# A change to a kernel

A Trainium2 kernel in raw Bass. Each change is traced through the code before it is run; then its result is given, and at the end why.

## The inputs

The reference program's inputs, by name, type and shape:

~~~text
x: float32 [8, 256, 128]
ctx_1024: float32 [8, 1601, 128]
mask_BxS2_bf0: bool [8, 1601]
g_xattn: float32 [1]
g_ffn: float32 [1]
L0_xattn_Wq: float32 [128, 1024]
L0_xattn_bq: float32 [1024]
L0_xattn_Wk: float32 [128, 1024]
L0_xattn_bk: float32 [1024]
L0_xattn_Wv: float32 [128, 1024]
L0_xattn_bv: float32 [1024]
L0_xattn_Wo: float32 [1024, 128]
L0_xattn_bo: float32 [128]
L0_ffn_W1: float32 [8, 128, 512]
L0_ffn_b1: float32 [8, 512]
L0_ffn_W2: float32 [8, 512, 128]
L0_ffn_b2: float32 [8, 128]
L0_ffn_Wr: float32 [128, 8]
L0_ffn_br: float32 [8]
~~~

## The kernel

This version passes the check below. Parts that the changes do not touch are left out, as marked.

~~~python
import concourse.bass as bass
from concourse import mybir
from contextlib import ExitStack
fp32 = mybir.dt.float32
bf16 = mybir.dt.bfloat16
i32 = mybir.dt.int32
u32 = mybir.dt.uint32
u8 = mybir.dt.uint8
ALU = mybir.AluOpType
ACT = mybir.ActivationFunctionType
AX = mybir.AxisListType
P = 128
B, S, D = 8, 256, 128
SK = 1601
H, DK = 16, 64
E, F = 8, 512
QT = S // P
NT = B * QT
PAIRS = H // 2
FC = F // P
W3 = 3 * P
AHEAD = 3
SLOTS = 8
TSLOTS = 4
SCALE = DK ** -0.5
MASKED = -1e30 / SCALE
FLOOR = 5e29
EPS = 1e-5
RS_MAGIC = float(0x5F3759DF)
TAIL = SK - (SK // P) * P
FULL = SK // P
CAP = B * S + 3 * P
PADS = QT + 1
PADROW = E * CAP
ROW = 2 * D + 1
MT = (B * S + E * (P - 1)) // P
RING = 8
EARLY = ((B - 1) * S - E * (P - 1) + P - 1) // P
TURNS = (MT - EARLY) // RING
NTILES = MT + 1
assert (MT - EARLY) % RING == 0 and NTILES % RING == 0
SP_PADS = 2
POOL_SUMS = 6
NOBODY = 1 << 20
class Count:
    def __init__(self, engine, sem):
        self.engine, self.sem, self.base, self.n = engine, sem, 0, 0
    def up(self, instruction):
        instruction.then_inc(self.sem, 1)
        self.n += 1
    def wait(self):
        self.engine.wait_ge(self.sem, self.base + self.n)
    def enter(self, turn, each):
        self.fixed, self.base, self.n, self.each = self.base + self.n, self.base + self.n + turn * each, 0, each
    def leave(self, turns):
        assert self.n == self.each, (self.n, self.each)
        self.base, self.n = self.fixed + turns * self.each, 0
def settle(engine):
    engine.nop(nofuse=True)
def wait(engine, sem, value):
    if not isinstance(value, int) or value > 0:
        engine.wait_ge(sem, value)
def flamingo_layer(nc, x, ctx_in, mask, g_attn, g_ffn, wq, bq, wk, bk, wv, bv, wo, bo, w1, b1, w2, b2, wr, br, out):
    ctx = ExitStack()
    with ctx:
        def sb(name, shape, dt=fp32):
            return ctx.enter_context(nc.sbuf_tensor(name, shape, dt))
        def pb(name):
            return ctx.enter_context(nc.psum_tensor(name, [P, 512], fp32))
        def sem(name):
            return ctx.enter_context(nc.semaphore(name))
        sorted_rows = nc.dram_tensor("sorted_rows", (PADROW + P, ROW), fp32, kind="Internal").ap()
# ... lines 73 to 96 left out
        mean_y = sb("mean_y", [B, D])
# ... lines 98 to 102 left out
        SEL_AT = W2_AT + FC * D
        PACK = SEL_AT + P
# ... lines 105 to 108 left out
        NB = 3 * PAIRS + E * FC
# ... lines 110 to 122 left out
        before = sb("before", [P, P], bf16)
# ... lines 124 to 126 left out
        CTXR = 4
        ctx_ring = sb("ctx_ring", [P, CTXR, FULL, D])
        tail_ring = sb("tail_ring", [P, CTXR, D])
        ctx_mean = sb("ctx_mean", [P, B])
# ... lines 131 to 194 left out
        ps_w = pb("ps_w")
# ... lines 196 to 198 left out
        ps_mean = ps_w[:, 0:B]
        ps_u = ps_w[:, 0:PAIRS * B]
        ps_y = ps_w[0:B, S:S + D]
        kv_banks, q_banks = [ps_t[0], ps_t[1], ps_o], [ps_qk, ps_v, ps_w]
# ... lines 203 to 209 left out
        ld_wq, ld_wk, ld_wv, ld_wo = sem("ld_wq"), sem("ld_wk"), sem("ld_wv"), sem("ld_wo")
# ... lines 211 to 215 left out
        pool_chain, dve_chain = sem("pool_chain"), sem("dve_chain")
# ... lines 217 to 233 left out
        csum_ready, late_csum_ready, mean_done, mean_kept = (sem("csum_ready"), sem("late_csum_ready"), sem("mean_done"),
                                                               sem("mean_kept"))
        u_done, u_kept, y_done, y_kept = sem("u_done"), sem("u_kept"), sem("y_done"), sem("y_kept")
# ... lines 237 to 242 left out
        tile_loaded = [sem(f"tile_loaded{r}") for r in range(RING)]
# ... lines 244 to 250 left out
        def _(sp):
# ... lines 252 to 261 left out
            sp.dma_start(bias_rows[3 * PAIRS:NB, :], b1.rearrange("e (c p) -> (e c) p", p=P)).then_inc(ld_bias, 16)
            sp.dma_start(wv_s[:, :], wv).then_inc(ld_wv, 16)
            sp.dma_start(wq_s[:, :], wq).then_inc(ld_wq, 16)
            sp.dma_start(mask_all[:, :, :], mask[:, 0:S].partition_broadcast(P)).then_inc(ld_mask, 16)
# ... lines 266 to 276 left out
            for b in range(B):
                r = b % CTXR
                wait(sp, mean_done, b - CTXR + 1)
                sp.dma_start(ctx_ring[:, r], ctx_in[b, 0:FULL * P, :].rearrange("(p j) d -> p j d", p=P)
                             ).then_inc(ld_ring[r], 16)
# ... lines 282 to 294 left out
            for k in range(EARLY):
                at = sp.value_load(tile_row[0:1, k:k + 1], min_val=0, max_val=PADROW)
                if k == 0:
                    sp.wait_ge(scattered, 16 * (NT - QT))
                sp.dma_start(tile_in[:, k], sorted_rows[bass.ds(at, P), :]).then_inc(tile_loaded[k], 16)
            sp.wait_ge(table_ready, 1)
            for k in range(EARLY, RING):
                at = sp.value_load(tile_row[0:1, k:k + 1], min_val=0, max_val=PADROW)
                if k == EARLY:
                    sp.wait_ge(scattered, 16 * NT)
                sp.dma_start(tile_in[:, k], sorted_rows[bass.ds(at, P), :]).then_inc(tile_loaded[k], 16)
            with sp.Fori(1, NTILES // RING) as i:
                for r in range(RING):
                    at = sp.value_load(tile_row[0:1, bass.ds(i * RING + r, 1)], min_val=0, max_val=PADROW)
                    sp.wait_ge(out_stored[r], i * 16)
                    sp.dma_start(tile_in[:, r], sorted_rows[bass.ds(at, P), :]).then_inc(tile_loaded[r], 16)
        @block.gpsimd
        def _(pool):
# ... lines 313 to 318 left out
            q_v = q_pad[:, :, :].rearrange("p (n two) s -> p n two s", two=2)
            pool.wait_ge(ident_ready, 1)
            g.memset(q_v[DK:P, :, 0, :], 0.0).then_inc(even_zero, 1)
            pool.wait_ge(even_zero, 1)
            n.up(g.memset(causal[:, :], 0.0))
            n.up(g.memset(ones_b[:, :], 1.0))
# ... lines 325 to 357 left out
            def normalise(p, h, slot):
                if h == 0:
                    pool.wait_ge(inv_ready, p + 1)
                g.tensor_tensor(prob[:, slot, 0:P], prob[:, slot, 0:P],
                                row_inv[:, slot, 0:1].to_broadcast([P, P]), ALU.mult).then_inc(prob_ready, 1)
                g.tensor_tensor(prob[:, slot, P:W3], prob[:, slot, P:W3],
                                row_inv[:, slot, 1:2].to_broadcast([P, S]), ALU.mult).then_inc(prob_ready, 1)
            def sum_context(b):
                r = b % CTXR
                pool.wait_ge(ld_ring[r], 32 * (b // CTXR + 1))
                n.up(g.tensor_tensor(ctx_ring[:, r, 0:6, :], ctx_ring[:, r, 0:6, :], ctx_ring[:, r, 6:12, :], ALU.add))
                n.wait()
                g.tensor_tensor(ctx_ring[:, r, 0:3, :], ctx_ring[:, r, 0:3, :], ctx_ring[:, r, 3:6, :], ALU.add
                                ).then_inc(csum_ready, 1)
            def residual_of(b):
                wait(pool, x2_ready, 2 * b)
                pool.wait_ge(ld_x[1], 16)
                g.tensor_tensor(residual[:, :, :], x_nat[:, bass.ds(b * QT, QT), :],
                                tg_bo[:, None, :].to_broadcast([P, QT, D]), ALU.add).then_inc(residual_ready, 1)
            def scatter(b):
                pool.wait_ge(slots_ready, b + 1)
                settle(pool)
                for t in range(QT):
                    g.indirect_dma_start(out=sorted_rows[:, :],
                                         out_offset=bass.IndirectOffsetOnAxis(ap=slot_i[:, t:t + 1], axis=0),
                                         in_=rows[:, t, :], in_offset=None).then_inc(scattered, 16)
            def batch(b, first=False, last=False):
                for j in range(PAIRS):
                    if not (last and j >= PAIRS - AHEAD):
                        for h in range(2):
                            normalise(8 * b + j + AHEAD, h, (2 * (j + AHEAD) + h) % SLOTS)
                    if j == 1:
                        if first:
                            pool.wait_ge(tgbo_ready, 1)
                        residual_of(b)
                    if j == 7 and not first:
                        scatter(b - 1)
                    if first and j + 2 < POOL_SUMS:
                        sum_context(j + 2)
            for j in range(AHEAD):
                for h in range(2):
                    normalise(j, h, 2 * j + h)
            pool.wait_ge(tg_ready, 1)
            g.tensor_scalar(tg_bo[:, :], bo_all[:, :], tg[:, 0:1], None, ALU.mult).then_inc(tgbo_ready, 1)
            sum_context(0)
            sum_context(1)
            batch(0, first=True)
            with pool.Fori(1, B - 1) as b:
                batch(b)
            batch(B - 1, last=True)
            pool.wait_ge(pad_ready, 1)
            pool.wait_ge(tile_loaded[1], 16)
            for e in range(SP_PADS, E):
                at = pool.value_load(pad_at[0:1, e:e + 1], min_val=0, max_val=PADROW - PADS * P)
                pool.dma_start(sorted_rows[bass.ds(at, PADS * P), :].rearrange("(p t) n -> p t n", p=P),
                               pad_rows[:, :, :]).then_inc(pool_padded, 16)
            out_rows = out.rearrange("b s d -> (b s) d")
            def store(tile, r):
                pool.wait_ge(out_ready, tile + 1)
                settle(pool)
                g.indirect_dma_start(
                    out=out_rows, out_offset=bass.IndirectOffsetOnAxis(
                        ap=tile_in[:, r, 2 * D:ROW].bitcast(i32), axis=0),
                    in_=tile_out[:, r, :], in_offset=None, bounds_check=B * S - 1, oob_is_err=False
                ).then_inc(out_stored[r], 16)
            pool.wait_ge(padded, 16 * (SP_PADS + 1))
            pool.wait_ge(pool_padded, 16 * (E - SP_PADS))
            scatter(B - 1)
            for tile in range(EARLY):
                store(tile, tile)
            with pool.Fori(0, TURNS) as i:
                for r in range(RING):
                    store(i * RING + EARLY + r, (EARLY + r) % RING)
            for r in range(RING):
                pool.wait_ge(out_stored[r], 16 * (TURNS + (r < EARLY)))
        @block.scalar
        def _(act):
            s = nc.scalar
            def context_now(b):
                act.wait_ge(ld_c[1], 16 * (B - 1))
                wait(act, inT_done, b)
                s.activation(ctx_now[:, :, :], ctx_nat[:, bass.ds(b * QT, QT), :], ACT.Copy
                             ).then_inc(ctxnow_ready, 1)
            def keep_inT(b):
                act.wait_ge(inT_done, b + 1)
                s.activation(in_T[:, :], ps_qk[:, :], ACT.Copy).then_inc(inT_ready, 1)
            def keep_q(p, j, bank):
                act.wait_ge(qk_done, p + 1)
                s.activation(q_pad[0:DK, 2 * j, :], bank[0:DK, 0:S], ACT.Identity,
                             bias=bias_T[0:DK, j:j + 1]).then_inc(qk_kept, 1)
            def keep_k(j, keys):
                s.activation(k_T[:, j, :], keys, ACT.Identity,
                             bias=bias_T[:, PAIRS + j:PAIRS + j + 1]).then_inc(qk_kept, 1)
            def keep_qk(p, j):
                keep_q(p, j, ps_qk)
                act.wait_ge(qodd_kept, p + 1)
                keep_k(j, ps_qk[:, S:2 * S])
            def keep_oT(b, p, j):
                act.wait_ge(pv_done, p + 1)
                wait(act, wo_done, b)
                s.activation(o_T[:, j, :], ps_o[:, 0:S], ACT.Identity,
                             bias=bias_T[:, 2 * PAIRS + j:2 * PAIRS + j + 1]).then_inc(oT_kept, 1)
            def keep_v(p, j, values=ps_v[:, 0:S]):
                act.wait_ge(v_done, p + 1)
                s.activation(v_nat[:, :, j * P:(j + 1) * P],
                             values.rearrange("p (t n) -> p t n", t=QT), ACT.Copy).then_inc(v_kept, 1)
            def exponential(p, h, slot):
                head = 2 * p + h
                act.wait_ge(max_ready, 2 * head + 2)
                wait(act, probT_done, head + 1 - SLOTS)
                for t, (lo, hi) in enumerate(((0, P), (P, W3))):
                    s.activation(prob[:, slot, lo:hi], masked[:, slot % 2, lo:hi], ACT.Exp,
                                 bias=neg_max[:, slot, t:t + 1], scale=-1.0,
                                 accum_out=row_sum[:, slot, t:t + 1]).then_inc(exp_done, 1)
            def keep_x2T(b):
                act.wait_ge(x2T_done, b + 1)
                s.activation(x2_T[:, :], ps_w[:, S:2 * S], ACT.Copy).then_inc(x2T_kept, 1)
            def batch(b, first=False, last=False):
                for j in range(PAIRS):
                    if j == 0 and not last:
                        context_now(b + 1)
                    if j == 4 and not first:
                        keep_x2T(b - 1)
                    if not (last and j >= PAIRS - AHEAD):
                        for h in range(2):
                            exponential(8 * b + j + AHEAD, h, (2 * (j + AHEAD) + h) % SLOTS)
                    if not last:
                        if j > 0:
                            keep_qk(8 * (b + 1) + j - 1, j - 1)
                            keep_v(8 * (b + 1) + j - 1, j - 1)
                    if first and j == 6:
                        act.wait_ge(u_done, 1)
                        s.activation(u_T[:, :, :], ps_u.rearrange("p (n b) -> p n b", b=B), ACT.Copy
                                     ).then_inc(u_kept, 1)
                    keep_oT(b, 8 * b + j, j)
                    if j == 0 and not last:
                        keep_inT(b + 1)
                    if first and j == 5:
                        act.wait_ge(mean_done, B)
                        s.activation(ctx_mean[:, :], ps_mean, ACT.Copy).then_inc(mean_kept, 1)
                if not last:
                    keep_qk(8 * (b + 1) + 7, 7)
                    keep_v(8 * (b + 1) + 7, 7)
            act.wait_ge(first_cT_done, 1)
            s.activation(cT, ps_s[0][:, 0:S], ACT.Copy).then_inc(first_cT_ready, 1)
            act.wait_ge(biasT_done, 1)
            s.activation(bias_T[:, :], ps_w[:, 0:NB], ACT.Copy).then_inc(biasT_ready, 1)
            act.wait_ge(biasT_ready, 1)
            for j in range(PAIRS):
                if j == X_AT:
                    act.wait_ge(inT_done, 1)
                    s.activation(xT, ps_s[1][:, 0:S], ACT.Copy).then_inc(inT_ready, 1)
                act.wait_ge(v_done, j + 1)
                keep_k(j, kv_banks[j % 3][:, 0:S])
                keep_v(j, j, kv_banks[j % 3][:, S:2 * S])
            act.wait_ge(ld_small, 16 * 5)
            s.activation(tg[:, :], gates[:, :], ACT.Tanh).then_inc(tg_ready, 1)
            act.wait_ge(even_zero, 1)
            act.wait_ge(odd_zero, 1)
            for j in range(PAIRS):
                keep_q(j, j, q_banks[j % 3])
                if 3 <= j < 3 + AHEAD:
                    for h in range(2):
                        exponential(j - 3, h, 2 * (j - 3) + h)
            batch(0, first=True)
            with act.Fori(1, B - 1) as b:
                batch(b)
            batch(B - 1, last=True)
            def keep_tileT(tile, r):
                act.wait_ge(tileT_done, tile + 1)
                s.activation(tile_T[:, r % 2, :], ps_x[r % 2][:, 0:P], ACT.Copy).then_inc(tileT_kept, 1)
            def keep_hidden(tile, r):
                act.wait_ge(h_done, tile + 1)
                for c in range(FC):
                    s.activation(hidden[:, r % 2, c * P:(c + 1) * P], ps_h[r % 2][:, c * P:(c + 1) * P], ACT.Relu,
                                 bias=w1_now[:, r % 2, B1_AT + c:B1_AT + c + 1]).then_inc(h_kept, 1)
            def expert_of(tile):
                return act.value_load(tile_expert[0:1, tile:tile + 1], min_val=0, max_val=E - 1)
            def early_w1(tile, expert):
                wait(act, h_kept, FC * (tile - 1))
                s.activation(w1_now[:, tile % 2, :], packs[:, bass.ds(expert, 1), 0:W2_AT], ACT.Copy
                             ).then_inc(w1_early, 1)
            act.wait_ge(early_table_ready, 1)
# ... lines 541 to 562 left out
        def _(dve):
            v = nc.vector
            n = Count(dve, dve_chain)
            def inverse_root_step(step, a, y, t, final):
                n.wait()
                if step == 0:
                    n.up(v.tensor_scalar(y.bitcast(i32), a.bitcast(i32), -0.5, RS_MAGIC, ALU.mult, ALU.add))
                elif step % 3 == 1:
                    n.up(v.tensor_tensor(t, y, y, ALU.mult))
                elif step % 3 == 2:
                    n.up(v.scalar_tensor_tensor(out=t, in0=t, scalar=-0.5, in1=a, op0=ALU.mult, op1=ALU.mult))
                else:
                    n.up(v.scalar_tensor_tensor(out=final if step == 9 else y, in0=t, scalar=1.5, in1=y,
                                                op0=ALU.add, op1=ALU.mult))
            def norm_stats(b):
                for t in range(b * QT, (b + 1) * QT):
                    n.up(v.bn_stats(stats[:, t, :], x_nat[:, t, :]))
            def norm_sums(b):
                n.wait()
                for t in range(b * QT, (b + 1) * QT):
                    n.up(v.bn_aggr(mv[:, t, :], stats[:, t, :]))
            def norm_scales(lo, hi, step):
                if step == 0:
                    n.wait()
                    n.up(v.tensor_scalar(rs_a[:, lo:hi], mv[:, lo:hi, 1], EPS, None, ALU.add))
                elif step < 11:
                    inverse_root_step(step - 1, rs_a[:, lo:hi], rs_y[:, lo:hi], rs_t[:, lo:hi], rstd[:, lo:hi])
                else:
                    n.wait()
                    n.up(v.scalar_tensor_tensor(out=nmr[:, lo:hi], in0=mv[:, lo:hi, 0], scalar=-1.0,
                                                in1=rstd[:, lo:hi], op0=ALU.mult, op1=ALU.mult))
            def normalise_x(b):
                wait(dve, inT_done, b)
                for t in range(QT):
                    i = b * QT + t
                    v.tensor_scalar(x_norm[:, t, :], x_nat[:, bass.ds(i, 1), :], rstd[:, bass.ds(i, 1)],
                                    nmr[:, bass.ds(i, 1)], ALU.mult, ALU.add).then_inc(xnorm_ready, 1)
            def mask_of(b):
                for lo, hi, keys in ((0, P, P), (P, W3, S)):
                    n.up(v.scalar_tensor_tensor(out=mask_now[:, lo:hi], in0=mask_all[:, bass.ds(b, 1), 0:keys],
                                                scalar=MASKED, in1=causal[:, lo:hi], op0=ALU.mult, op1=ALU.add))
                n.wait()
            def maximum(p, h, slot):
                head = 2 * p + h
                dve.wait_ge(scores_done, head + 1)
                wait(dve, exp_done, 2 * (head - 1))
                settle(dve)
                for t, (lo, hi) in enumerate(((0, P), (P, W3))):
                    v.tensor_tensor_reduce(out=masked[:, slot % 2, lo:hi], in0=ps_s[slot % 2][:, lo:hi],
                                           in1=mask_now[:, lo:hi], scale=-SCALE, scalar=FLOOR, op0=ALU.add,
                                           op1=ALU.min, accum_out=neg_max[:, slot, t:t + 1]).then_inc(max_ready, 1)
            def fix_sums(p, slot):
                dve.wait_ge(exp_done, 4 * p + 4)
                n.up(v.tensor_scalar(row_fix[:, slot:slot + 2, :], row_sum[:, slot:slot + 2, :], 1e-30, None,
                                     ALU.max))
            def invert_sums(p, slot):
                wait(dve, prob_ready, 4 * (p + 1) - 2 * SLOTS)
                n.wait()
                v.reciprocal(row_inv[:, slot:slot + 2, :], row_fix[:, slot:slot + 2, :]).then_inc(inv_ready, 1)
            def keep_probT(p, h, slot):
                head = 2 * p + h
                dve.wait_ge(probT_done, head + 1)
                wait(dve, pv_done, p - 1)
                v.tensor_copy(prob_T[:, slot % TSLOTS, :], ps_t[slot % 2][:, 0:W3]).then_inc(probT_kept, 1)
            def keep_qodd(p, j, bank=ps_qk):
                dve.wait_ge(qk_done, p + 1)
                v.tensor_scalar(q_pad[DK:P, 2 * j + 1, :], bank[DK:P, 0:S], bias_T[DK:P, j:j + 1], None, ALU.add
                                ).then_inc(qodd_kept, 1)
            def second_norm(b, step, bank=ps_w):
                a, y, t_ = rs_a[:, 0:QT], rs_y[:, 0:QT], rs_t[:, 0:QT]
                if step == 0:
                    dve.wait_ge(wo_done, b + 1)
                    dve.wait_ge(residual_ready, b + 1)
                    wait(dve, scattered, 16 * QT * b)
                    for t in range(QT):
                        v.scalar_tensor_tensor(out=rows[:, t, 0:D], in0=bank[:, t * D:(t + 1) * D],
                                               scalar=tg[:, 0:1], in1=residual[:, t, :], op0=ALU.mult, op1=ALU.add
                                               ).then_inc(x2_ready, 1)
                    n.up(v.tensor_copy(rows[:, :, 2 * D].bitcast(i32), token_ids[:, bass.ds(b * QT, QT)]))
                elif step == 1:
                    dve.wait_ge(x2_ready, 2 * (b + 1))
                    for t in range(QT):
                        n.up(v.bn_stats(stats2[:, t, :], rows[:, t, 0:D]))
                elif step == 2:
                    n.wait()
                    settle(dve)
                    for t in range(QT):
                        n.up(v.bn_aggr(mv2[:, t, :], stats2[:, t, :]))
                elif step == 3:
                    n.wait()
                    n.up(v.tensor_scalar(a, mv2[:, :, 1], EPS, None, ALU.add))
                elif step < 14:
                    inverse_root_step(step - 4, a, y, t_, rstd2[:, :])
                elif step == 14:
                    n.wait()
                    n.up(v.scalar_tensor_tensor(out=nmr2[:, :], in0=mv2[:, :, 0], scalar=-1.0, in1=rstd2[:, :],
                                                op0=ALU.mult, op1=ALU.mult))
                elif step == 15:
                    n.wait()
                    for t in range(QT):
                        v.tensor_scalar(rows[:, t, D:2 * D], rows[:, t, 0:D], rstd2[:, t:t + 1], nmr2[:, t:t + 1],
                                        ALU.mult, ALU.add).then_inc(rows_ready, 1)
# ... lines 665 to 687 left out
            def place(b, step):
# ... lines 689 to 699 left out
                elif step == 3:
                    n.wait()
                    v.tensor_copy(slot_i[:, :], slot_f[:, :]).then_inc(slots_ready, 1)
            def sum_context(b, step):
                r = b % CTXR
                if step == 0:
                    dve.wait_ge(ld_ring[r], 32 * (b // CTXR + 1))
                    n.up(v.tensor_tensor(ctx_ring[:, r, 0:6, :], ctx_ring[:, r, 0:6, :], ctx_ring[:, r, 6:12, :],
                                         ALU.add))
                else:
                    n.wait()
                    v.tensor_tensor(ctx_ring[:, r, 0:3, :], ctx_ring[:, r, 0:3, :], ctx_ring[:, r, 3:6, :], ALU.add
                                    ).then_inc(late_csum_ready, 1)
            def bias_columns(step):
                b1_T = bias_T[:, 3 * PAIRS:NB].rearrange("p (e c) -> p e c", e=E)
                if step == 0:
                    n.up(v.tensor_scalar(relu_b1[:, :, :], b1_T, 0.0, None, ALU.max))
                    v.tensor_copy(packs[:, :, B1_AT:W2_AT], b1_T).then_inc(b1_ready, 1)
                else:
                    n.wait()
                    v.tensor_tensor(relu_col[:, :, :, :], relu_b1[:, :, :, None].to_broadcast([P, E, FC, E]),
                                    eye[:, :, None, :].to_broadcast([P, E, FC, E]), ALU.mult).then_inc(col_ready, 1)
            def tiles_so_far(extra):
                n.up(v.scalar_tensor_tensor(out=count_1[:, :], in0=next_row[0:1, :], scalar=float(extra),
                                            in1=region[0:1, :], op0=ALU.add, op1=ALU.subtract))
                n.wait()
                n.up(v.tensor_tensor(full_c[:, :, :], count_1[:, :, None].to_broadcast([1, E, B * QT]),
                                     steps_f[:, None, :].to_broadcast([1, E, B * QT]), ALU.is_gt))
                n.wait()
                n.up(v.reduce_sum(tiles_e[:, :], full_c[:, :, :], AX.X))
            def passed_by(k0, k1):
                K = k1 - k0
                n.up(v.tensor_tensor(passed[:, 0:K, :], tile_f[:, 0:K, None].to_broadcast([1, K, E]),
                                     tiles_to[:, None, :].to_broadcast([1, K, E]), ALU.is_ge))
            def jumps_of(k0, k1):
                K = k1 - k0
                n.up(v.reduce_sum(tab_f[:, 0, k0:k1], passed[:, 0:K, :], AX.X))
                n.up(v.tensor_tensor(jumped[:, 0:K, :], passed[:, 0:K, :], jump[:, None, :].to_broadcast([1, K, E]),
                                     ALU.mult))
            def expert_and_jump(k0, k1):
                n.up(v.reduce_sum(tab_f[:, 1, k0:k1], jumped[:, 0:k1 - k0, :], AX.X))
                n.up(v.tensor_scalar(tile_expert[:, k0:k1], tab_f[:, 0, k0:k1], float(E - 1), None, ALU.min))
            def first_rows(k0, k1):
                n.up(v.scalar_tensor_tensor(out=tab_f[:, 1, k0:k1], in0=tile_f[:, 0:k1 - k0], scalar=float(P),
                                            in1=tab_f[:, 1, k0:k1], op0=ALU.mult, op1=ALU.add))
# ... lines 745 to 794 left out
            def between(b, j, at, first, last):
                here = 6 * j + at
                if first:
                    if 2 <= here < B:
                        norm_stats(here)
                    if 3 <= here < B + 1:
                        norm_sums(here - 1)
                    if 10 <= here < 22:
                        norm_scales(2 * QT, NT, here - 10)
                    if 22 <= here < 24:
                        bias_columns(here - 22)
                    if 26 <= here < 26 + 2 * (B - POOL_SUMS):
                        sum_context(POOL_SUMS + (here - 26) // 2, here % 2)
                    return
                if 4 <= here < 20:
                    second_norm(b - 1, here - 4)
                if 30 <= here < 36:
                    choose(b - 1, here - 30)
                if 38 <= here < 42:
                    place(b - 1, here - 38)
                if last and here >= 42:
                    for step in ((0,), (1,), (2,), (3,), (4, 5), (6, 7))[here - 42]:
                        early_table(step)
            def batch(b, first=False, last=False):
                for j in range(PAIRS):
                    p = 8 * b + j
                    ahead = not (last and j >= PAIRS - AHEAD)
                    if j == 0 and not last:
                        normalise_x(b + 1)
                    for h in range(2):
                        if ahead:
                            maximum(p + AHEAD, h, (2 * (j + AHEAD) + h) % SLOTS)
                        between(b, j, 2 * h, first, last)
                        if not (last and j == PAIRS - 1):
                            keep_probT(p + 1, h, (2 * j + 2 + h) % SLOTS)
                        between(b, j, 2 * h + 1, first, last)
                    if not last and j > 0:
                        keep_qodd(8 * (b + 1) + j - 1, j - 1)
                    if ahead:
                        fix_sums(p + AHEAD, 2 * (j + AHEAD) % SLOTS)
                    between(b, j, 4, first, last)
                    if ahead:
                        invert_sums(p + AHEAD, 2 * (j + AHEAD) % SLOTS)
                    between(b, j, 5, first, last)
                    if j == PAIRS - AHEAD - 1 and not last:
                        dve.wait_ge(max_ready, 4 * 8 * (b + 1))
                        mask_of(b + 1)
                    if first:
                        if j == 5:
                            n.up(v.tensor_copy(mask_f[:, :], mask_rows[:, :]))
                            n.wait()
                            v.tensor_tensor_scan(blind[:, :], mask_f[:, :], mask_f[:, :], 1.0, ALU.min, ALU.min
                                                 ).then_inc(y_kept, 1)
                        if j == 7:
                            dve.wait_ge(y_done, 1)
                            n.up(v.tensor_copy(mean_y[:, :], ps_y))
                            n.wait()
                            v.tensor_tensor(mean_rows[:, :, :], mean_y[:, None, :].to_broadcast([B, B, D]),
                                            ident[0:B, 0:B, None].to_broadcast([B, B, D]), ALU.mult
                                            ).then_inc(y_kept, 1)
                if not last:
                    keep_qodd(8 * (b + 1) + 7, 7)
            q_v = q_pad[:, :, :].rearrange("p (n two) s -> p n two s", two=2)
            v.memset(q_v[0:DK, :, 1, :], 0.0).then_inc(odd_zero, 1)
            dve.wait_ge(ld_x[0], 16)
            norm_stats(0)
            norm_sums(0)
            for step in range(12):
                norm_scales(0, QT, step)
            n.wait()
            normalise_x(0)
            dve.wait_ge(ld_mask, 16 * 2)
            dve.wait_ge(const_ready, CONSTS)
            mask_of(0)
            dve.wait_ge(biasT_ready, 1)
            for j in range(PAIRS):
                keep_qodd(j, j, q_banks[j % 3])
                if j > 2:
                    norm_scales(QT, 2 * QT, 2 * j - 6)
                if 3 <= j < 3 + AHEAD:
                    for h in range(2):
                        maximum(j - 3, h, 2 * (j - 3) + h)
                if j > 2:
                    norm_scales(QT, 2 * QT, 2 * j - 5)
                if 4 <= j < 4 + AHEAD:
                    fix_sums(j - 4, 2 * (j - 4))
                    invert_sums(j - 4, 2 * (j - 4))
                if j == 1:
                    dve.wait_ge(ld_x[1], 16)
                    norm_stats(1)
                if j == 2:
                    norm_sums(1)
# ... lines 887 to 889 left out
            n.wait()
            batch(0, first=True)
            dve.wait_ge(ld_small, 16 * 5)
            dve.wait_ge(const_ready, CONSTS)
# ... lines 894 to 904 left out
            def weights_of(tile, r, part):
                if part == 0:
                    dve.wait_ge(h_kept, FC * (tile - 1))
                    v.tensor_copy(w1_now[:, r % 2, :], packs[:, bass.ds(expert, 1), 0:W2_AT]).then_inc(w1_ready, 1)
                else:
                    wait(dve, y2_done, tile - W2R + 1)
                    v.tensor_copy(w2_now[:, r % W2R, :], packs[:, bass.ds(expert, 1), W2_AT:PACK]
                                  ).then_inc(w2_ready, 1)
            def finish(tile, r):
                dve.wait_ge(y2_done, tile + 1)
                v.scalar_tensor_tensor(out=tile_out[:, r, :], in0=ps_out[r % 2][:, 0:D], scalar=tg[:, 1:2],
                                       in1=tile_in[:, r, 0:D], op0=ALU.mult, op1=ALU.add).then_inc(out_ready, 1)
            def expert_of(tile):
                return dve.value_load(tile_expert[0:1, bass.ds(tile, 1)], min_val=0, max_val=E - 1)
# ... lines 919 to 954 left out
        def _(pe):
            t_ = nc.tensor
            def mm(out_, lhsT, rhs, start=True, stop=True, loose=False):
                return t_.matmul(out_, lhsT, rhs, start=start, stop=stop, skip_group_check=loose)
            def input_transposes(b):
                pe.wait_ge(xnorm_ready, 2 * b + 2)
                pe.wait_ge(ctxnow_ready, b)
                wait(pe, qk_kept, 16 * b)
                wait(pe, qodd_kept, 8 * b)
                for t in range(QT):
                    t_.transpose(ps_qk[:, t * P:(t + 1) * P], x_norm[:, t, :], ident[:, :])
                for t in range(QT):
                    last = t_.transpose(ps_qk[:, S + t * P:S + (t + 1) * P], ctx_now[:, t, :], ident[:, :])
                last.then_inc(inT_done, 1)
            def project_qk(b, j):
                p = 8 * b + j
                if j == 0:
                    pe.wait_ge(inT_ready, b + 1)
                wait(pe, qk_kept, 2 * p)
                wait(pe, qodd_kept, p)
                mm(ps_qk[:, 0:S], wq_s[:, j * P:(j + 1) * P], xT)
                mm(ps_qk[:, S:2 * S], wk_s[:, j * P:(j + 1) * P], cT).then_inc(qk_done, 1)
            def first_kv(j):
                bank = kv_banks[j % 3]
                wait(pe, qk_kept, j - 2)
                wait(pe, v_kept, j - 2)
                mm(bank[:, 0:S], wk_s[:, j * P:(j + 1) * P], cT)
                for t in range(QT):
                    last = mm(bank[:, S + t * P:S + (t + 1) * P], cT[:, t * P:(t + 1) * P],
                              wv_s[:, j * P:(j + 1) * P])
                last.then_inc(v_done, 1)
            def first_q(j):
                wait(pe, qk_kept, PAIRS + j - 2 if j > 2 else 0)
                wait(pe, qodd_kept, j - 2)
                mm(q_banks[j % 3][:, 0:S], wq_s[:, j * P:(j + 1) * P], xT).then_inc(qk_done, 1)
            def project_v(b, j):
                p = 8 * b + j
                wait(pe, v_kept, p)
                for t in range(QT):
                    last = mm(ps_v[:, t * P:(t + 1) * P], cT[:, t * P:(t + 1) * P], wv_s[:, j * P:(j + 1) * P])
                last.then_inc(v_done, 1)
            def scores(p, j, h, kept=None):
                head = 2 * p + h
                pe.wait_ge(qk_kept, 2 * p + 2 if kept is None else kept)
                if h == 1:
                    pe.wait_ge(qodd_kept, p + 1)
                wait(pe, max_ready, 2 * (head - 1))
                mm(ps_s[h][:, 0:P], q_pad[:, 2 * j + h, 0:P], k_T[:, j, 0:P])
                mm(ps_s[h][:, P:W3], q_pad[:, 2 * j + h, P:S], k_T[:, j, :]).then_inc(scores_done, 1)
            def transpose_probs(p, h, slot):
                head = 2 * p + h
                pe.wait_ge(prob_ready, 2 * head + 2)
                wait(pe, probT_kept, head - 1)
                for i in range(3):
                    last = t_.transpose(ps_t[slot % 2][:, i * P:(i + 1) * P], prob[:, slot, i * P:(i + 1) * P],
                                        ident[:, :])
                last.then_inc(probT_done, 1)
            def values(p, j):
                pe.wait_ge(probT_kept, 2 * p + 2)
                pe.wait_ge(v_kept, p + 1)
                wait(pe, oT_kept, p)
                for t in range(QT):
                    for h in range(2):
                        slot = (2 * j + h) % TSLOTS
                        last = mm(ps_o[h * DK:(h + 1) * DK, t * P:S],
                                  v_nat[:, t, (2 * j + h) * DK:(2 * j + h + 1) * DK],
                                  prob_T[:, slot, t * S:t * S + S - t * P], start=t == 0, stop=t == QT - 1)
                last.then_inc(pv_done, 1)
            def output_projection(b):
                wait(pe, slots_ready, b)
                for t in range(QT):
                    for c in range(PAIRS):
                        if t == 0 and c >= PAIRS - 2:
                            pe.wait_ge(oT_kept, 8 * b + c + 1)
                        mm(ps_w[:, t * P:(t + 1) * P], o_T[:, c, t * P:(t + 1) * P], wo_s[:, c, :],
                           start=c == 0, stop=False)
                    last = mm(ps_w[:, t * P:(t + 1) * P], blind[:, t * P:(t + 1) * P],
                              mean_rows[:, bass.ds(b, 1), :], start=False, stop=True)
                last.then_inc(wo_done, 1)
            def norm_transposes(b):
                pe.wait_ge(rows_ready, 2 * b + 2)
                for t in range(QT):
                    last = t_.transpose(ps_w[:, S + t * P:S + (t + 1) * P], rows[:, t, D:2 * D], ident[:, :])
                last.then_inc(x2T_done, 1)
            def router(b):
                pe.wait_ge(x2T_kept, b + 1)
                for t in range(QT):
                    last = mm(ps_lg[:, t, :], x2_T[:, t * P:(t + 1) * P], wr_s[:, :])
                last.then_inc(logits_done, 1)
            def ranks(b):
                pe.wait_ge(choice_ready, b + 1)
                mm(ps_rk[:, 0, :], before[:, :], choice_b[:, 0, :])
                mm(ps_rk[:, 1, :], before[:, :], choice_b[:, 1, :], stop=False)
                mm(ps_rk[:, 1, :], ones_b[:, :], choice_b[:, 0, :], start=False)
                mm(ps_ct, ones_b[:, :], choice_b[:, 0, :], stop=False)
                mm(ps_ct, ones_b[:, :], choice_b[:, 1, :], start=False).then_inc(rank_done, 1)
            def mean_of(b):
                r = b % CTXR
                if b < POOL_SUMS:
                    pe.wait_ge(csum_ready, b + 1)
                else:
                    pe.wait_ge(late_csum_ready, b + 1 - POOL_SUMS)
                for i in range(3):
                    mm(ps_mean[:, b:b + 1], ctx_ring[:, r, i, :], mean_w[:, :], start=i == 0, stop=False)
                mm(ps_mean[:, b:b + 1], tail_ring[:, r, :], mean_w[:, :], start=False).then_inc(mean_done, 1)
            def means_through_wv():
                pe.wait_ge(mean_kept, 1)
                for c in range(PAIRS):
                    last = mm(ps_u[:, c * B:(c + 1) * B], wv_s[:, c * P:(c + 1) * P], ctx_mean[:, :])
                last.then_inc(u_done, 1)
            def means_through_wo():
                pe.wait_ge(u_kept, 1)
                for c in range(PAIRS):
                    last = mm(ps_y, u_T[:, c, :], wo_s[:, c, :], start=c == 0, stop=c == PAIRS - 1)
                last.then_inc(y_done, 1)
            def last_projection(c):
                b = B - 1
                if c == 0:
                    pe.wait_ge(qk_kept, 16 * B)
                    pe.wait_ge(qodd_kept, 8 * B)
                    for t in range(QT):
                        mm(ps_qk[:, t * P:(t + 1) * P], blind[:, t * P:(t + 1) * P], mean_rows[:, b, :], stop=False,
                           loose=True)
                pe.wait_ge(oT_kept, 8 * b + c + 1)
                for t in range(QT):
                    last = mm(ps_qk[:, t * P:(t + 1) * P], o_T[:, c, t * P:(t + 1) * P], wo_s[:, c, :],
                              start=False, stop=c == PAIRS - 1, loose=True)
                if c == PAIRS - 1:
                    last.then_inc(wo_done, 1)
            def empty_product(e):
                if e == 0:
                    pe.wait_ge(b1_ready, 1)
                    pe.wait_ge(col_ready, 1)
                    pe.wait_ge(ld_ffn, 16 * (E + 2))
                    pe.wait_ge(v_kept, 8 * B)
                for c in range(FC):
                    last = mm(ps_c, relu_col[:, e, c, :], w2_s[:, e, c, :], start=e + c == 0,
                              stop=e + c == E + FC - 2)
                if e == E - 1:
                    last.then_inc(empty_done, 1)
            def batch(b, first=False, last=False):
                for j in range(PAIRS):
                    p = 8 * b + j
                    for h in range(2):
                        if not (last and j >= PAIRS - AHEAD):
                            scores(p + AHEAD, (j + AHEAD) % PAIRS, h)
                        if not (last and j == PAIRS - 1):
                            transpose_probs(p + 1, h, (2 * j + 2 + h) % SLOTS)
                    if not last and j > 0:
                        project_qk(b + 1, j - 1)
                        project_v(b + 1, j - 1)
                    if first and j == 0:
                        pe.wait_ge(ld_wo, 16)
                    if first and j < 5:
                        mean_of(j)
                    if first and j == 5:
                        for late in range(5, B):
                            mean_of(late)
                    if first and j == 6:
                        means_through_wv()
                    if first and j == 7:
                        means_through_wo()
                    if j == 6 and not first:
                        ranks(b - 1)
                    if last:
                        empty_product(j)
                    values(p, j)
                    if last and j > 0:
                        last_projection(j - 1)
                    if j == 0 and not last:
                        input_transposes(b + 1)
                    if j == 3 and not first:
                        norm_transposes(b - 1)
                    if j == 4 and not first:
                        router(b - 1)
                if last:
                    last_projection(PAIRS - 1)
                else:
                    if first:
                        pe.wait_ge(y_kept, 2)
                    output_projection(b)
                    project_qk(b + 1, 7)
                    project_v(b + 1, 7)
            pe.wait_ge(ident_ready, 1)
            pe.wait_ge(ld_c[0], 16)
            for t in range(QT):
                last = t_.transpose(ps_s[0][:, t * P:(t + 1) * P], ctx_nat[:, t, :], ident[:, :])
            last.then_inc(first_cT_done, 1)
            pe.wait_ge(ld_bias, 16 * 4)
            t_.transpose(ps_w[:, 0:NB], bias_rows[:, :], ident[0:NB, 0:NB]).then_inc(biasT_done, 1)
            pe.wait_ge(first_cT_ready, 1)
            pe.wait_ge(ld_wk, 16)
            pe.wait_ge(ld_wv, 16)
            for j in range(PAIRS):
                if j == X_AT:
                    pe.wait_ge(xnorm_ready, QT)
                    for t in range(QT):
                        last = t_.transpose(ps_s[1][:, t * P:(t + 1) * P], x_norm[:, t, :], ident[:, :])
                    last.then_inc(inT_done, 1)
                first_kv(j)
            pe.wait_ge(ld_wq, 16)
            pe.wait_ge(inT_ready, 1)
# ... lines 1157 to 1165 left out
            for h in range(2):
                transpose_probs(0, h, h)
            batch(0, first=True)
            pe.wait_ge(ld_small, 16 * 5)
            with pe.Fori(1, B - 1) as b:
# ... lines 1171 to 1174 left out
            def tile_transpose(tile, r, turn):
                pe.wait_ge(tile_loaded[r], 16 * turn + 16)
                wait(pe, tileT_kept, tile - 1)
                t_.transpose(ps_x[r % 2][:, 0:P], tile_in[:, r, D:2 * D], ident[:, :]).then_inc(tileT_done, 1)
            def first_product(tile, r, early=False):
                pe.wait_ge(tileT_kept, tile + 1)
                if early:
                    pe.wait_ge(w1_early, tile + 1)
                else:
                    pe.wait_ge(w1_ready, tile + 1 - EARLY)
                wait(pe, h_kept, FC * (tile - 1))
                for c in range(FC):
                    last = mm(ps_h[r % 2][:, c * P:(c + 1) * P], w1_now[:, r % 2, c * P:(c + 1) * P],
                              tile_T[:, r % 2, :])
                last.then_inc(h_done, 1)
            def second_product(tile, r):
                wait(pe, out_ready, tile - 1)
                mm(ps_out[r % 2][:, 0:D], w2_now[0:E, r % W2R, SEL_AT - W2_AT:PACK - W2_AT], rest[:, :], stop=False)
                for c in range(FC):
                    pe.wait_ge(h_kept, FC * tile + c + 1)
                    last = mm(ps_out[r % 2][:, 0:D], hidden[:, r % 2, c * P:(c + 1) * P],
                              w2_now[:, r % W2R, c * D:(c + 1) * D], start=False, stop=c == FC - 1)
                last.then_inc(y2_done, 1)
# ... lines 1198 to 1223 left out
X_AT = 3
LN_AT = 1
CONSTS = 17
PER_BATCH = 37
_INS = ['x', 'ctx_1024', 'mask_BxS2_bf0', 'g_xattn', 'g_ffn', 'L0_xattn_Wq', 'L0_xattn_bq', 'L0_xattn_Wk', 'L0_xattn_bk',
        'L0_xattn_Wv', 'L0_xattn_bv', 'L0_xattn_Wo', 'L0_xattn_bo', 'L0_ffn_W1', 'L0_ffn_b1', 'L0_ffn_W2', 'L0_ffn_b2',
        'L0_ffn_Wr', 'L0_ffn_br']
def kernel(**inputs):
# ... lines 1232 to 1236 left out
    for name in _INS:
        a = np.ascontiguousarray(inputs[name])
        arrays[f"in_{name}"] = a
        args.append(nc.dram_tensor(f"in_{name}", a.shape, mybir.dt.from_np(a.dtype), kind="ExternalInput").ap())
    result = nc.dram_tensor("out_0", (B, S, D), fp32, kind="ExternalOutput").ap()
# ... lines 1242 to 1245 left out
~~~

## The check

Each version is built for the chip and then run in the instruction-level simulator with its race detector on. The run must end, and the outputs must be finite and agree with the reference within bounds. A version can fail by a data race, a semaphore race, a deadlock, NaN or inf, wrong values, a read of memory that it has not written, or a refusal by the build. The simulator fills memory that was never written with NaN and refuses most reads of bytes that still belong to an earlier tile. The race detector takes semaphore waits and drains, with what follows from them, as order. Queue order serves between TensorE's matmuls and transposes, except in the row-tile case below; on another engine it does not order a compute instruction's write after an earlier compute instruction's read, whatever the distance. It also counts as data races, when nothing orders them, two engines on one PSUM bank and 32-partition quadrant, reads included; two matmuls from different row tiles of one tiling mode into one bank and quadrant; and two Pool instructions in which different Q7 cores both read or both write the same 16 partitions, the cores being counted from each operand's start partition. A wait on an engine's compute instruction covers its earlier compute instructions. Most reads of SBUF or PSUM bytes last written under another tensor's name are refused, padding included.

## Change 1, to the kernel above

~~~diff
--- before.py
+++ after.py
@@ -40,7 +40,8 @@
 NTILES = MT + 1
 assert (MT - EARLY) % RING == 0 and NTILES % RING == 0
 SP_PADS = 2
-POOL_SUMS = 6
+POOL_SUMS = 4
+SUM_AT = (24, 27, 31, 33)
 NOBODY = 1 << 20
 class Count:
     def __init__(self, engine, sem):
@@ -392,21 +393,20 @@
                         residual_of(b)
                     if j == 7 and not first:
                         scatter(b - 1)
-                    if first and j + 2 < POOL_SUMS:
-                        sum_context(j + 2)
+                    if first and j + 1 < POOL_SUMS:
+                        sum_context(j + 1)
+            sum_context(0)
             for j in range(AHEAD):
                 for h in range(2):
                     normalise(j, h, 2 * j + h)
             pool.wait_ge(tg_ready, 1)
             g.tensor_scalar(tg_bo[:, :], bo_all[:, :], tg[:, 0:1], None, ALU.mult).then_inc(tgbo_ready, 1)
-            sum_context(0)
-            sum_context(1)
             batch(0, first=True)
             with pool.Fori(1, B - 1) as b:
                 batch(b)
             batch(B - 1, last=True)
             pool.wait_ge(pad_ready, 1)
-            pool.wait_ge(tile_loaded[1], 16)
+            pool.wait_ge(tile_loaded[0], 16)
             for e in range(SP_PADS, E):
                 at = pool.value_load(pad_at[0:1, e:e + 1], min_val=0, max_val=PADROW - PADS * P)
                 pool.dma_start(sorted_rows[bass.ds(at, PADS * P), :].rearrange("(p t) n -> p t n", p=P),
@@ -486,15 +486,15 @@
                             keep_qk(8 * (b + 1) + j - 1, j - 1)
                             keep_v(8 * (b + 1) + j - 1, j - 1)
                     if first and j == 6:
+                        act.wait_ge(mean_done, B)
+                        s.activation(ctx_mean[:, :], ps_mean, ACT.Copy).then_inc(mean_kept, 1)
+                    if first and j == 7:
                         act.wait_ge(u_done, 1)
                         s.activation(u_T[:, :, :], ps_u.rearrange("p (n b) -> p n b", b=B), ACT.Copy
                                      ).then_inc(u_kept, 1)
                     keep_oT(b, 8 * b + j, j)
                     if j == 0 and not last:
                         keep_inT(b + 1)
-                    if first and j == 5:
-                        act.wait_ge(mean_done, B)
-                        s.activation(ctx_mean[:, :], ps_mean, ACT.Copy).then_inc(mean_kept, 1)
                 if not last:
                     keep_qk(8 * (b + 1) + 7, 7)
                     keep_v(8 * (b + 1) + 7, 7)
@@ -515,10 +515,10 @@
             act.wait_ge(even_zero, 1)
             act.wait_ge(odd_zero, 1)
             for j in range(PAIRS):
-                keep_q(j, j, q_banks[j % 3])
                 if 3 <= j < 3 + AHEAD:
                     for h in range(2):
                         exponential(j - 3, h, 2 * (j - 3) + h)
+                keep_q(j, j, q_banks[j % 3])
             batch(0, first=True)
             with act.Fori(1, B - 1) as b:
                 batch(b)
@@ -803,8 +803,10 @@
                         norm_scales(2 * QT, NT, here - 10)
                     if 22 <= here < 24:
                         bias_columns(here - 22)
-                    if 26 <= here < 26 + 2 * (B - POOL_SUMS):
-                        sum_context(POOL_SUMS + (here - 26) // 2, here % 2)
+                    if here in SUM_AT:
+                        sum_context(POOL_SUMS + SUM_AT.index(here), 0)
+                    if here - 1 in SUM_AT:
+                        sum_context(POOL_SUMS + SUM_AT.index(here - 1), 1)
                     return
                 if 4 <= here < 20:
                     second_norm(b - 1, here - 4)
@@ -868,12 +870,12 @@
             mask_of(0)
             dve.wait_ge(biasT_ready, 1)
             for j in range(PAIRS):
-                keep_qodd(j, j, q_banks[j % 3])
                 if j > 2:
                     norm_scales(QT, 2 * QT, 2 * j - 6)
                 if 3 <= j < 3 + AHEAD:
                     for h in range(2):
                         maximum(j - 3, h, 2 * (j - 3) + h)
+                keep_qodd(j, j, q_banks[j % 3])
                 if j > 2:
                     norm_scales(QT, 2 * QT, 2 * j - 5)
                 if 4 <= j < 4 + AHEAD:
@@ -979,6 +981,8 @@
                 wait(pe, qk_kept, j - 2)
                 wait(pe, v_kept, j - 2)
                 mm(bank[:, 0:S], wk_s[:, j * P:(j + 1) * P], cT)
+                if j == 0:
+                    pe.wait_ge(ld_wv, 16)
                 for t in range(QT):
                     last = mm(bank[:, S + t * P:S + (t + 1) * P], cT[:, t * P:(t + 1) * P],
                               wv_s[:, j * P:(j + 1) * P])
@@ -1020,7 +1024,7 @@
                                   v_nat[:, t, (2 * j + h) * DK:(2 * j + h + 1) * DK],
                                   prob_T[:, slot, t * S:t * S + S - t * P], start=t == 0, stop=t == QT - 1)
                 last.then_inc(pv_done, 1)
-            def output_projection(b):
+            def output_projection(b, first):
                 wait(pe, slots_ready, b)
                 for t in range(QT):
                     for c in range(PAIRS):
@@ -1028,6 +1032,8 @@
                             pe.wait_ge(oT_kept, 8 * b + c + 1)
                         mm(ps_w[:, t * P:(t + 1) * P], o_T[:, c, t * P:(t + 1) * P], wo_s[:, c, :],
                            start=c == 0, stop=False)
+                    if first:
+                        pe.wait_ge(y_kept, 2)
                     last = mm(ps_w[:, t * P:(t + 1) * P], blind[:, t * P:(t + 1) * P],
                               mean_rows[:, bass.ds(b, 1), :], start=False, stop=True)
                 last.then_inc(wo_done, 1)
@@ -1103,15 +1109,16 @@
                     if not last and j > 0:
                         project_qk(b + 1, j - 1)
                         project_v(b + 1, j - 1)
-                    if first and j == 0:
+                    if first and j == 6:
                         pe.wait_ge(ld_wo, 16)
-                    if first and j < 5:
-                        mean_of(j)
+                    if first and 1 <= j < 5:
+                        mean_of(j - 1)
                     if first and j == 5:
-                        for late in range(5, B):
-                            mean_of(late)
+                        mean_of(4)
+                        mean_of(5)
                     if first and j == 6:
-                        means_through_wv()
+                        mean_of(6)
+                        mean_of(7)
                     if first and j == 7:
                         means_through_wo()
                     if j == 6 and not first:
@@ -1119,6 +1126,8 @@
                     if last:
                         empty_product(j)
                     values(p, j)
+                    if first and j == 6:
+                        means_through_wv()
                     if last and j > 0:
                         last_projection(j - 1)
                     if j == 0 and not last:
@@ -1130,9 +1139,7 @@
                 if last:
                     last_projection(PAIRS - 1)
                 else:
-                    if first:
-                        pe.wait_ge(y_kept, 2)
-                    output_projection(b)
+                    output_projection(b, first)
                     project_qk(b + 1, 7)
                     project_v(b + 1, 7)
             pe.wait_ge(ident_ready, 1)
@@ -1144,7 +1151,6 @@
             t_.transpose(ps_w[:, 0:NB], bias_rows[:, :], ident[0:NB, 0:NB]).then_inc(biasT_done, 1)
             pe.wait_ge(first_cT_ready, 1)
             pe.wait_ge(ld_wk, 16)
-            pe.wait_ge(ld_wv, 16)
             for j in range(PAIRS):
                 if j == X_AT:
                     pe.wait_ge(xnorm_ready, QT)
~~~

### Trace

**Step 1. The hunks.**
- `POOL_SUMS` goes from 6 to 4 and `SUM_AT` is added: this alters who sums `ctx_ring`, and the counts of `csum_ready` and `late_csum_ready`.
- Pool: `sum_context(0)` moves ahead of the first `normalise`; sums 1 to 3 go to j = 0..2. The pad wait changes from `tile_loaded[1]` to `tile_loaded[0]`.
- Activation: the `ctx_mean` copy moves to j = 6 and the `u_T` copy to j = 7, both before `keep_oT`. In the first-q loop `exponential` precedes `keep_q`.
- Vector: the sums are at 24, 27, 31, 33 with their second halves one place later. `maximum` precedes `keep_qodd`.
- PE: the `ld_wv` wait moves into `first_kv(0)`; `mean_of` moves to j = 1..6; `means_through_wv` follows `values`; the `ld_wo` wait is at j = 6; the `y_kept` wait moves inside `output_projection`.

**Step 2. Do the context sums add up?** Pool raises `csum_ready` four times, for b = 0..3. `mean_of(3)` waits for 4. For b = 4..7, `mean_of` waits `late_csum_ready` at 1..4. `SUM_AT.index` gives batches 4, 5, 6, 7. The second halves fall at 25, 28, 32, 34, none of them in `SUM_AT`. Batch 4 uses slot 0 and waits `ld_ring[0]` at 64. SP reloads that slot after `mean_done` reaches 1, which PE gives at j = 1. Batch 7 needs `mean_done` at 4, given at j = 4. The Vector halves are parted by `n.wait()`. Counts agree.

**Step 3. Can the sums and means deadlock?** At j = 5 PE asks for late sums 1 and 2, made at Vector places 25 and 28, both in j = 4. Place 28 stands after `keep_qodd(8 + 3, 3)` and `fix_sums(7, ...)`; the first needs `project_qk(1, 3)`, which PE issued in its j = 4, the second needs exponentials of Activation's j = 4. At j = 6 PE asks for sums 3 and 4, places 32 and 34 in Vector j = 5, which need PE's j = 5 scores, transposes and `project_qk(1, 4)`. All of these precede the wait on PE. No cycle.

**Step 4. Do the moved copies cycle?** At j = 6 Activation waits `mean_done` at 8; PE raises it before `values(6)`. Activation then keeps oT 6 after `values(6)`. PE waits `mean_kept` after that `values`. At j = 7 Activation waits `u_done`, raised by PE at the end of j = 6, and PE waits `u_kept` before `means_through_wo`. The order closes on both sides. The bank `ps_w` holds `ps_mean`, `ps_u` and `ps_y`; Activation's two reads are each awaited (`mean_kept`, `u_kept`) before PE writes the bank again.

**Step 5. Is `ps_w` free when `mean_of(0)` writes it?** It was a `q_banks` entry, last read by `keep_q(5)` and `keep_qodd(5)`. Now `mean_of(0)` runs at j = 1, after `input_transposes(1)`, which waits `qk_kept` 16 and `qodd_kept` 8. That covers both readers.

**Step 6. Does the swapped first-q loop hold?** `exponential(0, ...)` now precedes `keep_q(3)`. `first_q(j)` needs `keep_q(j - 3)`: for j = 3, 4, 5 these are `keep_q(0)`, `(1)`, `(2)`, all before it. The PE loop that issues the first scores is left out, so its `kept` value is not seen; scores of pair 0 read only pair 0's q and k. `maximum(0, 1)` needs `qodd_kept` 1, from j = 0. In the batch, `scores(3, ...)` reads `q_pad` rows of pair 3. `maximum(2, 0)` waits `exp_done` 6, which includes `exponential(1, 0)`, issued after `keep_q(3)`; scores(3, 0) waits for that maximum through `max_ready` 10. The printed lines hold.

**Step 7. The load waits.** In `first_kv(0)` the k product reads only `wk_s` and `cT`; `wv_s` is read after the new wait. `wo_s` is first read in `means_through_wo` at j = 7, after the j = 6 wait. The pad wait on tile 0 leaves tile 1's row read unordered with Pool's pad writes; tiles 2 to 6 had that standing already, EARLY being 903 // 128 = 7. The rows are runtime values, with no overlap shown.

**Step 8. What did the `y_kept` wait guard?** Formerly PE waited `y_kept` at 2 before all of `output_projection(0)`. Vector raises the second count after
`n.up(v.tensor_copy(mean_y[:, :], ps_y))`, `n.wait()` and the `mean_rows` product. So the wait guarded two things: `mean_rows` and `blind` being ready, and the read of `ps_y` being over. Now the wait stands after the eight `o_T` products of t = 0. The `blind` matmul, the only reader of `mean_rows` there, is still covered. Is the `ps_y` read?

**Step 9. Trace that read.** `ps_y = ps_w[0:B, S:S + D]`: partitions 0 to 7, columns 256 to 383. The projection at t = 0, c = 0 writes `ps_w[:, 0:P]`: partitions 0 to 127, columns 0 to 127. The columns are disjoint. `pb` makes [128, 512] fp32, 2048 bytes a partition, so both lie in one bank, and both touch quadrant 0. The Trainium skill's PSUM page states that a TensorE write and a VectorE read on one bank and quadrant collide even at disjoint columns.

**Step 10. Does another wait order them?** PE raises `y_done` in `means_through_wo` at j = 7, then runs `values(7, 7)`: it waits `probT_kept` 16 (Vector's `keep_probT(7, 1)`, at j = 6), `v_kept` 8 and `oT_kept` 7. Then `wait(pe, slots_ready, b)` with b = 0 issues no wait. Products c = 0..5 follow with no wait at all; c = 6 and 7 wait only for `oT_kept`, from Activation, and `keep_oT(7)` waits `pv_done`, not Vector's copy. Vector's copy sits at the end of its j = 7, after `dve.wait_ge(y_done, 1)`, place 47 and `invert_sums`. Nothing on PE between `y_done` and c = 0 waits for it. Since PE can issue c = 0 before or during the copy, the two accesses are unordered on every schedule.

**Step 11. Weighing.** The counts, the ring and the load waits close; the unseen scores loop stays a small doubt. The unordered pair in steps 9 and 10 is fixed by the program and met in batch 0, before any output. Values may well stay right, since the columns differ and `start` clears bits, not data. The forecast is that the race detector reports a PSUM bank conflict on `ps_w` between PE's first output projection and Vector's copy of `ps_y`.

Verdict before the run: it fails with a data race (chance of passing: 4 in 100).

### Result

The version failed with a data race.

~~~text
PsumBankConflict: PSUM bank conflict (core 0): DVE READ(ps_w) and the earlier PE WRITE(ps_w) both use PSUM bank 7, partitions 0-31, and nothing orders them: the earlier instruction is PE instruction #253 and engine DVE is only synchronized with PE instructions through #243.
Prior Instruction I-3930 :  PE Matmult out=[dt.float32@ps_w_set:[[512, 128], [1, 128]]] in=[dt.float32@wo_s_set+640:[[1024, 128], [1, 128]], dt.float32@o_T_set+1280:[[2048, 128], [1, 128]]] start_tensor_calc=False stop_tensor_calc=False tile_size=(128, 128) tile_position=(0, 0) 
Current Instruction I-2168 : DVE TensorCopy wait:S[y_done]>=1 out=[dt.float32@mean_y_set:[[128, 8], [1, 128]]] in=[dt.float32@ps_w_set+256:[[512, 8], [1, 128]]]  update:S[dve_chain]++1
~~~

## Trying a fix

Steps 8 to 10 found this fault. PE #253, with `o_T` offset 1280 and `wo_s` offset 640, is the c = 5 product of t = 0; #243 raises `y_done`. DVE's I-2168 is the `mean_y` copy. The copy needs its own `y_kept` count, awaited before c = 0.

~~~diff
--- before.py
+++ after.py
@@ -850,6 +850,6 @@
                         if j == 7:
                             dve.wait_ge(y_done, 1)
-                            n.up(v.tensor_copy(mean_y[:, :], ps_y))
-                            n.wait()
+                            v.tensor_copy(mean_y[:, :], ps_y).then_inc(y_kept, 1)
+                            dve.wait_ge(y_kept, 2)
                             v.tensor_tensor(mean_rows[:, :, :], mean_y[:, None, :].to_broadcast([B, B, D]),
                                             ident[0:B, 0:B, None].to_broadcast([B, B, D]), ALU.mult
@@ -1027,4 +1027,6 @@
             def output_projection(b, first):
                 wait(pe, slots_ready, b)
+                if first:
+                    pe.wait_ge(y_kept, 2)
                 for t in range(QT):
                     for c in range(PAIRS):
@@ -1034,5 +1036,5 @@
                            start=c == 0, stop=False)
                     if first:
-                        pe.wait_ge(y_kept, 2)
+                        pe.wait_ge(y_kept, 3)
                     last = mm(ps_w[:, t * P:(t + 1) * P], blind[:, t * P:(t + 1) * P],
                               mean_rows[:, bass.ds(b, 1), :], start=False, stop=True)
~~~

PE now starts the projection after the second `y_kept`, the `ps_y` copy, and runs `blind` products after the third, `mean_rows`. Vector's own wait orders the third increment after both counted ones, so the wait at 2 should not race. The copy needs nothing from that projection, so no cycle appears. A left-out user of `y_kept`, or a later fault this one hid, such as the pad wait on `tile_loaded[0]`, remains the risk. Chance of passing: 85 in 100.

The patched version passed the check.

The pass, not run on a chip, confirms that the three hunks together cure the fault; none was tried alone. It does not prove that "The copy needs its own `y_kept` count": the old wait in its old place would also order the copy, but take back that part of the change. The patch gives up the overlap of the `o_T` products with the copy and keeps the one with the `mean_rows` product.

## Why change 1 failed

The deciding rule, from the check and the Trainium skill's PSUM page, goes by bank and 32-partition quadrant, so disjoint columns do not separate a TensorE write from a VectorE read. Before the change, `pe.wait_ge(y_kept, 2)` ahead of `output_projection(b)` held back every product until Vector had finished with `ps_y`. That page has overlapping accesses of this kind raise `PSUM_COLLISION`, with reads mostly wrong.

The trace in hindsight. The forecast was right. Steps 8 to 10 decided it: they hold, and the message names their pair. One statement in step 11 is unsound: "Values may well stay right, since the columns differ". The PSUM page gives wrong data in colliding reads even at disjoint columns, so on a chip `mean_y` is at risk when the two overlap. Step 6 rested partly on the left-out loop of first scores. The patched version keeps `tile_loaded[0]`, the swapped loops and the moved means, so the doubts of steps 6 and 7 raise no fault under this check.

To carry over. When a wait is moved later past some matmuls, list every access it guarded, including another engine's read or write of the same PSUM bank and quadrant even at other columns, and check that each skipped matmul still has an order after every such access that conflicts with it.
